# A change to a kernel

A Trainium2 kernel in raw Bass. Each change is traced through the code before it is run; then its result is given, and at the end why.

## The inputs

From the reference program:

~~~python
kernel_name = 'mk_xattn_ffn_d1_seqx_r4_ab06d1'
~~~

The reference program's inputs, by name, type and shape:

~~~text
x: float32 [4, 1024, 256]
ctx_1024: float32 [4, 64, 256]
mask_Bx1xSxS2_ik1: int32 [4, 1, 1024, 64]
L0_xattn_Wq: float32 [256, 256]
L0_xattn_bq: float32 [256]
L0_xattn_Wk: float32 [256, 16]
L0_xattn_bk: float32 [16]
L0_xattn_Wv: float32 [256, 16]
L0_xattn_bv: float32 [16]
L0_xattn_Wo: float32 [256, 256]
L0_xattn_bo: float32 [256]
L0_ffn_mix_kernel: float32 [3, 256]
L0_ffn_W1: float32 [9, 256, 64]
L0_ffn_b1: float32 [9, 64]
L0_ffn_W2: float32 [9, 64, 256]
L0_ffn_b2: float32 [9, 256]
L0_ffn_Wo1: float32 [256, 64]
L0_ffn_bo1: float32 [64]
L0_ffn_Wo2: float32 [64, 9]
L0_ffn_bo2: float32 [9]
L0_ffn_gamma: float32 [256]
L0_ffn_beta: float32 [256]
~~~

## The kernel

This version passes the check below. Parts that the changes do not touch are left out, as marked.

~~~python
from contextlib import ExitStack
import numpy as np
import concourse.bass as bass
from concourse import mybir
F32 = mybir.dt.float32
F32R = mybir.dt.float32r
BF16 = mybir.dt.bfloat16
I32 = mybir.dt.int32
ALU = mybir.AluOpType
ACT = mybir.ActivationFunctionType
AX = mybir.AxisListType
P = 128
B, S, D = 4, 1024, 256
SK = 64
H, DK = 16, 16
NPATH, DM = 9, 64
CH = 512
NJ = S // CH
# ... lines 19 to 28 left out
C_MI = C_D2 + 2 * SK
C_SM = C_MI + CH // 2
# ... lines 31 to 62 left out
def layer_program(nc, x, ctx, mask, Wq, bq, Wk, bk, Wv, bv, Wo, bo, mixk, W1, b1, W2, b2,
                  Wo1, bo1, Wo2, bo2, gamma, beta, consts, out):
    with ExitStack() as stack:
# ... lines 66 to 92 left out
        kst, ksth, kstl = sb("kst", [P, 2 * SK]), sb("ksth", [P, 2 * SK], F32R), sb("kstl", [P, 2 * SK], F32R)
# ... lines 94 to 100 left out
        mT = sb("mT", [P, NJ, CH], BF16)
# ... lines 102 to 107 left out
        qr, ql = sb("qr", [P, KD, CH], F32R), sb("ql", [P, KD, CH], F32R)
        mx = sb("mx", [P, NT, H])
        nm = sb("nm", [P, NT, 4, 2 * H], BF16)
        nmT = sb("nmT", [P, CH], BF16)
# ... lines 112 to 140 left out
        ps = stack.enter_context(nc.psum_tensor("ps", [P, 8, CH], F32))
        ident = cst[:, C_ID:C_ID + P]
        ident_b = cst[:, C_IB:C_IB + P // 2].bitcast(BF16)
        mask_ident = cst[:, C_MI:C_MI + CH // 2].bitcast(BF16)
        max_rows = cst[:, C_SM:C_SM + 2 * SK].bitcast(BF16)
        def bf16_bank(bank):
            return ps[:, bank, 0:CH // 2].bitcast(BF16)
        s_ident, s_rows, s_cst = sem("identity_loaded"), sem("score_constants_loaded"), sem("other_constants_loaded")
        s_ctx, s_wk, s_wq = sem("context_loaded"), sem("key_value_weights_loaded"), sem("wq_loaded")
        s_bq = sem("bq_loaded")
        s_wo_in, s_wf = sem("wo_loaded"), sem("ffn_weights_loaded")
        s_x = [sem(f"x_loaded{j}") for j in range(NJ)]
        s_m = [sem(f"mask_loaded{j}") for j in range(NJ)]
        s_bc32, s_bcr = sem("spread_constants_loaded"), sem("spread_constants_rounded")
        s_init = sem("memsets_done")
        s_wqh, s_wql, s_w1h, s_w1l = sem("wq_hi"), sem("wq_lo"), sem("w1_hi"), sem("w1_lo")
        s_w2h, s_w2l, s_ones = sem("w2_hi"), sem("w2_lo"), sem("b2_selector_ones")
        s_setup_pe, s_setup_v = sem("setup_products"), sem("setup_copies")
        s_km = sem("score_operands_built")
        s_ln1s, s_ln1p = sem("ln1_stats"), sem("ln1_mean_and_var")
        s_ln1v, s_ln1r, s_ln1b, s_ln1 = sem("ln1_var"), sem("ln1_rstd"), sem("ln1_bias"), sem("ln1_done")
        s_ln2s, s_ln2p = sem("ln2_stats"), sem("ln2_mean_and_var")
        s_ln2v, s_ln2r, s_ln2b, s_ln2 = sem("ln2_var"), sem("ln2_rstd"), sem("ln2_bias"), sem("ln2_done")
        s_ln3s, s_ln3p = sem("ln3_stats"), sem("ln3_mean_and_var")
        s_ln3v, s_ln3r, s_ln3 = sem("ln3_var"), sem("ln3_rstd"), sem("ln3_done")
        s_ln1d = sem("first_ln1_upper_tiles")
        s_mb, s_xb = sem("mask_bias"), sem("x_plus_bo")
        s_mTp, s_mT = sem("maskT_in_psum"), sem("maskT_copied")
        s_xTp, s_xTh, s_xTl = sem("xT_in_psum"), sem("xT_hi"), sem("xT_lo")
        s_qp, s_q, s_qr, s_ql = sem("q_in_psum"), sem("q_copied"), sem("q_rounded"), sem("q_remainder")
        s_kr = sem("keys_rounded_and_whole")
        s_sn, s_mx = sem("scores_for_max"), sem("max_taken")
        s_nmh, s_nm = sem("negmax_hi"), sem("negmax_split")
        s_nTp, s_nT = sem("negmaxT_in_psum"), sem("negmaxT_copied")
        s_st, s_e = sem("scoresT_in_psum"), sem("exp_done")
        s_o, s_dn, s_osb = sem("pv_in_psum"), sem("denominators_in_psum"), sem("pv_copied")
        s_inv, s_invh = sem("denominators_inverted"), sem("inverse_rounded")
        s_rd, s_bc, s_oT = sem("inverse_split"), sem("inverse_spread"), sem("attn_normalised")
        s_wo, s_x1 = sem("wo_in_psum"), sem("x1_done")
        s_x2p, s_x2T = sem("x2T_in_psum"), sem("x2T_copied")
        s_early1, s_early2, s_early, s_earlyh = sem("early_one_term"), sem("early_two_terms"), sem("early_mixed"), sem("early_hi")
        s_earlyl, s_edge = sem("early_lo"), sem("last_column_products")
        s_mix1, s_mix2, s_xm = sem("mix_one_term"), sem("mix_two_terms"), sem("mixed")
        s_xmh, s_xml = sem("mixed_hi"), sem("mixed_lo")
        s_f, s_fa, s_fv = sem("ffn_slot_filled"), sem("ffn_slot_read_by_act"), sem("ffn_slot_read_by_dve")
        s_th = sem("tanh_taken")
        s_gsum, s_gmax, s_gcand, s_oh = sem("gate_sum"), sem("gate_max"), sem("gate_cand"), sem("onehot")
        s_x1b, s_yg, s_yo = sem("x1_plus_beta"), sem("times_gamma"), sem("out_ready")
        s_lf, s_lfa, s_lfv = sem("last_ffn_filled"), sem("last_ffn_read_by_act"), sem("last_ffn_read_by_dve")
        s_lhh, s_lhl, s_lones = sem("last_selected_hi"), sem("last_selected_lo"), sem("last_b2_selector_ones")
        s_lyg, s_lx1b, s_lyo = sem("last_times_gamma"), sem("last_x1_plus_beta"), sem("last_out_ready")
        s_tb, s_tn, s_tg, s_ty = sem("tail_bias"), sem("tail_normalised"), sem("tail_times_gamma"), sem("tail_out_ready")
        s_xh2f, s_hh, s_hl = sem("xh2_kept"), sem("selected_hi"), sem("selected_lo")
        s_out = [sem(f"out_stored{j}") for j in range(NJ)]
        def at(b, per_row, n):
            return b * per_row + n
        xr = x.rearrange("b (j k p) d -> p b j k d", p=P, k=NT)
        outr = out.rearrange("b (j k p) d -> p b j k d", p=P, k=NT)
        mr = mask.rearrange("b o (j k p) s -> p (b o) j k s", p=P, k=NT)
        SPREAD_BANKS = (0, 1, 4, 5)
        def quarter(g):
            return slice(32 * g, 32 * g + 32)
        def half_rows(a):
            return slice(64 * a, 64 * a + 64)
        def banks_for_max(n, f):
            return (6, 2) if n and not f else (2, 4)
        def row_broadcast(vec, n, parts=P):
            return vec.rearrange("(o n) -> o n", o=1).broadcast_to([parts, n])
        HALVES = ((0, 1), (2, 3))
        LAST_GROUPS = ((0, 1), (2,), (3,))
        BEFORE_TAIL = NJ * (B - 1)
        TAIL_LN = (ln3, ln2)
        NFA, NFV, NU = NM, NM + 3, 2 * NM + 3
        class Path:
            def __init__(self, filled, read_by_act, read_by_dve, hi_done, lo_done):
                self.s_f, self.s_fa, self.s_fv, self.s_hh, self.s_hl = filled, read_by_act, read_by_dve, hi_done, lo_done
            def filled(self, b, j, use):
                return self.count(b, j, NU, self.uses.index(use) + 1)
            def read_by_act(self, b, j, n):
                return self.count(b, j, NFA, n)
            def read_by_dve(self, b, j, n):
                return self.first + self.count(b, j, NFV, n)
        class Usual(Path):
            uses = ["h0", "h4", "h1", "gate", "rep0", "h2", "h3", "rep1", "rep2", "rep3", "rep4", "w2a", "w2b"]
            by_act = [u in ("h4", "h0", "h1", "h2", "h3") for u in uses]
            w2 = HALVES
            first = 1
            def count(self, b, j, per, n):
                return at(b, NJ * per, j * per + n)
            def bank(self, j, use):
                return 6 + (j * NU + self.uses.index(use)) % 2
            def h(self, m, rows=slice(0, P)):
                return hs[rows, m, :]
            def selected(self, m, r):
                return hs[0:r, m, :] if m < 4 else h4s[0:r, :]
            def hi(self, m, r):
                return hmh[0:r, m, :]
            def lo(self, m, r):
                return hml[0:r, m, :]
            def x(self, k):
                return xh2f[:, k, :]
        class BehindSteps(Usual):
            uses = ["h0", "h4", "h1", "gate", "h2", "h3", "rep0", "rep1", "rep2", "rep3", "rep4", "w2a", "w2b"]
            by_act = [u in ("h4", "h0", "h1", "h2", "h3") for u in uses]
        class Last(Path):
            uses = ["h4", "h0", "h1", "gate", "h2", "h3", "rep0", "rep1", "rep2", "rep3", "rep4", "w2a", "w2b", "w2c"]
            banks = {"h4": 4, "h0": 0, "h1": 1, "h2": 2, "h3": 3, "gate": 5, "rep0": 0, "rep1": 1, "rep2": 2, "rep3": 3,
                     "rep4": 4, "w2a": 5, "w2b": 0, "w2c": 1}
            w2 = LAST_GROUPS
            first = 0
            def count(self, b, j, per, n):
                return n
            def bank(self, j, use):
                return self.banks[use]
            def h(self, m, rows=slice(0, P)):
                return e[rows, m, :]
            def selected(self, m, r):
                return e[0:r, m, :] if m < 4 else e[0:r, 5, :]
            def hi(self, m, r):
                return lhh[0:r, m, :] if m < 4 else xTh[0:r, 0, :]
            def lo(self, m, r):
                return qr[0:r, m, :] if m < KD else lhl[0:r, m - KD, :] if m < 4 else xTl[0:r, 0, :]
            def x(self, k):
                group = [k in tiles for tiles in self.w2].index(True)
                i = self.w2[group].index(k)
                return ps[:, self.banks[("w2a", "w2b", "w2c")[group]], i * D:(i + 1) * D]
# ... lines 267 to 273 left out
        def _(sp):
# ... lines 275 to 323 left out
            for half in range(2):
                h = slice(2 * half, 2 * half + 2)
                sp.wait_ge(s_ty, half + 1)
                sp.dma_start(outr[:, B - 1, 0, h], y[:, h, :]).then_inc(s_out[0], 16)
                sp.wait_ge(s_lyo, half + 1)
# ... lines 329 to 332 left out
        def _(pe):
# ... lines 334 to 380 left out
                pe.wait_ge(s_q, at(b, NJ * KD, j * KD))
                pe.wait_ge(s_qr, at(b, NJ, j))
                for c in range(KD):
                    if bank == 0:
                        pe.wait_ge(s_x2T, at(b, NJ * KD, (j - 2) * KD + c + 1))
                    for k in range(NT):
                        mm = nc.tensor.transpose(ps[:, bank + c, k * P:(k + 1) * P], xh1[:, k, c * P:(c + 1) * P], ident)
                    mm.then_inc(s_xTp, 1)
                if first:
                    mask_transposed(b, j, mask_bank)
            def wq(b, j, bank, first_f=False):
                pe.wait_ge(s_xTl, at(b, NJ, j + 1))
                if first_f:
                    pe.wait_ge(s_x1, at(b, 2 * NJ, 2 * j - 2))
                elif bank == 0:
                    pe.wait_ge(s_x2T, at(b, NJ * KD, (j - 1) * KD))
                for m in range(KD):
                    ms = slice(m * P, (m + 1) * P)
                    two_pass(ps[:, bank + m, :], (lambda k: wqh[:, k, ms], lambda k: wql[:, k, ms]), lambda k: xTh[:, k, :])
                    third_pass(ps[:, bank + m, :], lambda k: wqh[:, k, ms], lambda k: xTl[:, k, :]).then_inc(s_qp, 1)
            def scores_for_max(b, j, k, banks):
                if k == 0:
                    pe.wait_ge(s_qr, at(b, NJ, j + 1))
                    pe.wait_ge(s_km, at(b, 3, 1))
                    pe.wait_ge(s_mT, at(b, NJ, j + 1))
                if banks[k % 2] == 2 and k < 2:
                    pe.wait_ge(s_rd, at(b, NJ, j))
                if banks[k % 2] == 4 and k < 2:
                    pe.wait_ge(s_oT, at(b, 2 * NJ, 2 * j))
                if banks[k % 2] == 6 and k < 2:
                    pe.wait_ge(s_q, at(b, NJ * KD, (j + 1) * KD))
                if k >= 2:
                    pe.wait_ge(s_mx, at(b, NJ * NT, j * NT + k - 1))
                ks = slice(k * P, (k + 1) * P)
                bank = banks[k % 2]
                for a in range(2):
                    r = half_rows(a)
                    nc.tensor.matmul(ps[:, bank + a, :], mT[r, j, ks], mask_ident[r, :], start=True, stop=False)
                for m in range(KD):
                    for a in range(2):
                        r = half_rows(a)
                        mm = nc.tensor.matmul(ps[:, bank + a, m * 256:(m + 1) * 256], qr[r, m, ks], kmx[r, :],
                                              start=False, stop=(m == KD - 1))
                mm.then_inc(s_sn, 1)
            def negmax_transposed(b, j, bank, n):
                pe.wait_ge(s_nm, at(b, NJ, j + 1))
                if n:
                    pe.wait_ge(s_q, at(b, NJ * KD, (j + 1) * KD))
                for k in range(NT):
                    mm = nc.tensor.transpose(bf16_bank(bank)[:, k * P:(k + 1) * P], nm[:, k, :, :], ident_b)
                mm.then_inc(s_nTp, 1)
            def scores_transposed(b, j, t, front):
                if t == 0:
                    if front:
                        pe.wait_ge(s_mT, at(b, NJ, j + 2))
                    else:
                        pe.wait_ge(s_nT, at(b, NJ, j + 1))
                    pe.wait_ge(s_q, at(b, NJ * KD, (j + 1) * KD))
                    pe.wait_ge(s_km, at(b, 3, 2))
                    pe.wait_ge(s_mx, at(b, NJ * NT, (j + 1) * NT))
                for g in range(4):
                    if t and g % 2 == 0:
                        pe.wait_ge(s_e, at(b, NJ * 4, j * 4 + g // 2 + 1))
                    nc.tensor.matmul(ps[:, 2 + g, :], ksth[quarter(g), :], qr[quarter(g), t, :], start=True, stop=False)
                for g in range(4):
                    nc.tensor.matmul(ps[:, 2 + g, :], kstl[quarter(g), :], qr[quarter(g), t, :], start=False, stop=False)
# ... lines 447 to 455 stand in the diff
                    nc.tensor.matmul(ps[:, 2 + g, :], max_rows[quarter(g), t * P:(t + 1) * P], nmT[quarter(g), :],
                                     start=False, stop=True).then_inc(s_st, 1)
            def pv(b, j, front, f):
                pe.wait_ge(s_km, at(b, 3, 3))
                if front and f:
                    pe.wait_ge(s_q, at(b, NJ * KD, (j + 2) * KD))
                else:
                    pe.wait_ge(s_x2T, at(b, NJ * KD, j * KD))
                for half in range(2):
                    pe.wait_ge(s_e, at(b, NJ * 4, j * 4 + 2 * half + 2))
                    for p in range(4):
                        mm = nc.tensor.matmul(ps[32 * p:32 * p + 32, half, :], vd[:, :], e[:, 4 * half + p, :],
                                              start=True, stop=True)
                mm.then_inc(s_o, 1)
                for p in range(NPAIR):
                    for k in range(NT):
                        mm = nc.tensor.matmul(ps[32 * k:32 * k + 32, 2, 0:P], cst[:, C_E + 32 * p:C_E + 32 * p + 32],
                                              e[:, p, k * P:(k + 1) * P], start=(p == 0), stop=(p == NPAIR - 1))
                mm.then_inc(s_dn, 1)
            def spread(b, j):
                pe.wait_ge(s_rd, at(b, NJ, j + 1))
                pe.wait_ge(s_osb, at(b, NJ, j + 1))
                for c in range(KD):
                    for k in range(NT):
                        mm = nc.tensor.matmul(ps[:, SPREAD_BANKS[k], c * P:(c + 1) * P], bc[quarter(k), c, :],
                                              rDs[quarter(k), :], start=True, stop=True)
                mm.then_inc(s_bc, 1)
            def project_out(b, j, tiles):
                pe.wait_ge(s_oT, at(b, 2 * NJ, 2 * j + tiles[0] // 2 + 1))
                for k in tiles:
                    for c in range(KD):
                        mm = nc.tensor.matmul(ps[:, k // 2, (k % 2) * D:(k % 2 + 1) * D], osb[:, c, k * P:(k + 1) * P],
                                              wo[:, c, :], start=(c == 0), stop=(c == KD - 1))
                mm.then_inc(s_wo, 1)
            def t2(b, j, bank=0):
                pe.wait_ge(s_x1, at(b, 2 * NJ, 2 * (j + 1)))
                pe.wait_ge(s_ln2, at(b, NJ, j + 1))
                for c in range(KD):
                    for k in range(NT):
                        mm = nc.tensor.transpose(ps[:, bank + c, k * P:(k + 1) * P], xh2[:, j, k, c * P:(c + 1) * P], ident)
                    mm.then_inc(s_x2p, 1)
            def take_slot(b, j, use, L):
                if L is last:
                    if use == "h4":
                        pe.wait_ge(s_x2T, at(b, NJ * KD, NJ * KD))
                        pe.wait_ge(s_oT, at(b, 2 * NJ, 2 * NJ))
                    elif use[:3] == "rep":
                        pe.wait_ge(L.s_fa, min(int(use[3]) + 2, NFA))
                    elif use == "w2a":
                        pe.wait_ge(L.s_fv, 1)
                    elif use == "w2b":
                        pe.wait_ge(L.s_fv, 2)
                    elif use == "w2c":
                        pe.wait_ge(L.s_fv, 3)
                else:
                    before = j * NU + L.uses.index(use) - 2
                    if before < 0:
                        pe.wait_ge(L.s_fv, L.read_by_dve(b, 0, before + 1))
                    else:
                        act = L.by_act[before % NU]
                        reads = sum(L.by_act[i % NU] == act for i in range(before + 1))
# ... lines 517 to 535 left out
            def rep(b, j, m, L=usual):
                o = take_slot(b, j, f"rep{m}", L)
                if m == 0:
                    pe.wait_ge(s_oh, at(b, NJ, j + 1))
                for k in range(NT):
                    ks = slice(k * P, (k + 1) * P)
                    for a in range(2):
                        p = 2 * m + a
                        if p < NPATH:
                            sel = oh[:, k, p:p + 1].broadcast_to([P, DM])
                            mm = nc.tensor.matmul(o[a * DM:(a + 1) * DM, ks], sel, ident_b, start=True, stop=True)
                        else:
                            mm = nc.tensor.matmul(o[DM:, ks], oh[:, k, :], ident_b,
                                                  start=True, stop=True)
                mm.then_inc(L.s_f, 1)
            def w2_product(b, j, k, terms, L=usual):
                group = [k in tiles for tiles in L.w2].index(True)
                use, i = ("w2a", "w2b", "w2c")[group], L.w2[group].index(k)
                if i == 0 and terms == "hi":
                    take_slot(b, j, use, L)
                o = ps[:, L.bank(j, use), i * D:(i + 1) * D]
                ks = slice(k * P, (k + 1) * P)
                for m in range(NM):
                    r = rows_of(m)
                    if terms == "hi":
                        if k == 0:
                            pe.wait_ge(L.s_hh, L.count(b, j, NM, m + 1))
                        nc.tensor.matmul(o, L.hi(m, r)[:, ks], w2h[0:r, m, :], start=(m == 0), stop=False)
                        nc.tensor.matmul(o, L.hi(m, r)[:, ks], w2l[0:r, m, :], start=False, stop=False)
                    else:
                        if k == 0:
                            pe.wait_ge(L.s_hl, L.first + L.count(b, j, NM, m + 1))
                        mm = nc.tensor.matmul(o, L.lo(m, r)[:, ks], w2h[0:r, m, :], start=False, stop=(m == NM - 1))
                if k == L.w2[group][-1] and terms == "lo":
                    mm.then_inc(L.s_f, 1)
            def w2_tiles(b, j, tiles, L=usual):
                for k in tiles:
                    w2_product(b, j, k, "hi", L)
                    w2_product(b, j, k, "lo", L)
            def step(n, front, f, after, late=None):
                banks = banks_for_max(n, f)
                fb = 0 if f else 6
                if n:
                    scores_transposed(*n, 0, front)
                if late:
                    wq(*front, fb, f)
                    t2(*late, 6 if f else 0)
                    scores_transposed(*n, 1, front)
                if f:
                    w1(*f, 0)
                    w1(*f, 4)
                if n and not late:
                    scores_transposed(*n, 1, front)
                if front and not late and n != (0, 0):
                    wq(*front, fb)
                if not n:
                    values()
                if f:
                    w1(*f, 1)
                    gate(*f)
                if n:
                    pv(*n, front, f)
                if f:
                    rep(*f, 0)
                    w1(*f, 2)
                    w1(*f, 3)
                elif front:
                    scores_for_max(*front, 0, banks)
                    scores_for_max(*front, 1, banks)
                if not n:
                    t1(*after, 6, 1)
                if n:
# ... lines 608 to 617 stand in the diff
                    scores_for_max(*front, 3, banks)
                if not n:
                    wq(*after, fb)
                if n:
# ... lines 622 to 633 stand in the diff
                    w2_product(*f, 2, "hi")
                    w2_product(*f, 0, "lo")
                    w2_tiles(*f, (1,))
                    w2_product(*f, 2, "lo")
                if f and front:
                    w2_tiles(*f, (3,))
                if front:
                    negmax_transposed(*front, 3 if f else 6 if n else 0, n)
                if after and n and not f:
                    t1(*after, 6)
                if f:
                    t2(*n)
                if f and not front:
                    w2_tiles(*f, (3,))
                if after and f:
                    t1(*after, 0)
            context_transposed()
            t1(0, 0, 6)
            keys()
            pe.wait_ge(s_wqh, 1)
            pe.wait_ge(s_wql, 1)
            pe.wait_ge(s_rows, 16)
            step(None, (0, 0), None, (0, 1))
            pe.wait_ge(s_cst, 16)
            pe.wait_ge(s_bcr, 1)
            pe.wait_ge(s_wo_in, 32)
            step((0, 0), (0, 1), None, (1, 0))
            step((0, 1), (1, 0), None, (1, 1), (0, 0))
            for done in (s_w1h, s_w1l, s_w2h, s_w2l):
                pe.wait_ge(done, 1)
            for r in range(1, B - 1):
                step((r, 0), (r, 1), (r - 1, 0), (r + 1, 0), (0, 1) if r == 1 else None)
                step((r, 1), (r + 1, 0), (r - 1, 1), (r + 1, 1))
            step((B - 1, 0), (B - 1, 1), (B - 2, 0), None)
            step((B - 1, 1), None, (B - 2, 1), None)
            f0, f1 = (B - 1, 0), (B - 1, 1)
            w1(*f0, 0, behind)
            w1(*f0, 4, behind)
            w1(*f0, 1, behind)
            gate(*f0, behind)
            w1(*f0, 2, behind)
            w1(*f0, 3, behind)
            rep(*f0, 0, behind)
            rep(*f0, 1, behind)
            w1(*f1, 4, last)
            rep(*f0, 2, behind)
            w1(*f1, 0, last)
            rep(*f0, 3, behind)
            w1(*f1, 1, last)
            rep(*f0, 4, behind)
            gate(*f1, last)
            w1(*f1, 2, last)
            w1(*f1, 3, last)
            for m in range(NM):
                rep(*f1, m, last)
            w2_tiles(*f0, range(NT), behind)
            w2_tiles(*f1, range(NT), last)
        @block.scalar
        def _(act):
            def load(dst, src, s):
                act.dma_start(dst, src).then_inc(s, 16)
            load(ctx_in, ctx.rearrange("b s d -> s b d"), s_ctx)
            load(wq32, Wq.rearrange("(c p) n -> p c n", p=P), s_wq)
            load(wk[:, :, :], Wk.rearrange("(c p) n -> p c n", p=P), s_wk)
            load(wv[:, :, :], Wv.rearrange("(c p) n -> p c n", p=P), s_wk)
            load(bks[:, :], bk.rearrange("(h p o) -> h p o", h=1, o=1).broadcast_to([P // DK, DK, 1]), s_wk)
            load(bvs[:, :], row_broadcast(bv, DK), s_wk)
            load(bqs[:, :], bq.rearrange("(c p) -> p c", p=P), s_bq)
            def wq_high():
                act.wait_ge(s_wq, 16)
                nc.scalar.activation(wqh[:, :, :], wq32, ACT.Copy).then_inc(s_wqh, 1)
            def split_ffn_weights():
                act.wait_ge(s_wf, 16 * WF_LOADS)
                nc.scalar.activation(w1h[:, :, :], w1_32, ACT.Copy).then_inc(s_w1h, 1)
                nc.scalar.activation(w2h[:, 0:4, :], w2_32[:, 0:4, :], ACT.Copy)
                r = DM + NPATH
                nc.scalar.activation(w2h[0:r, 4, :], w2_32[0:r, 4, :], ACT.Copy).then_inc(s_w2h, 1)
            def mask_copy(b, j, mask_bank):
                act.wait_ge(s_mTp, at(b, NJ, j + 1))
                nc.scalar.activation(mT[:, j, :], bf16_bank(mask_bank), ACT.Copy).then_inc(s_mT, 1)
            def copies_t1(b, j, bank, first=False, mask_bank=2):
                if not first:
                    act.wait_ge(s_st, at(b, NJ * NPAIR, (j - 1) * NPAIR))
                    mask_copy(b, j, mask_bank)
                act.wait_ge(s_qp, at(b, NJ * KD, j * KD))
                for c in range(KD):
                    act.wait_ge(s_xTp, at(b, NJ * KD, j * KD + c + 1))
                    nc.scalar.activation(xTh[:, c, :], ps[:, bank + c, :], ACT.Copy).then_inc(s_xTh, 1)
                if first:
                    mask_copy(b, j, mask_bank)
            def q_copy(b, j, bank):
                if (b, j) == (0, 0):
                    act.wait_ge(s_bq, 16)
                act.wait_ge(s_st, at(b, NJ * NPAIR, j * NPAIR))
                for m in range(KD):
                    act.wait_ge(s_qp, at(b, NJ * KD, j * KD + m + 1))
                    nc.scalar.activation(q[:, m, :], ps[:, bank + m, :], ACT.Identity, bias=bqs[:, m:m + 1]).then_inc(s_q, 1)
            def q_round(b, j):
                act.wait_ge(s_q, at(b, NJ * KD, (j + 1) * KD))
                nc.scalar.activation(qr[:, :, :], q[:, :, :], ACT.Copy).then_inc(s_qr, 1)
            def maxima(b, j, bank):
                act.wait_ge(s_nTp, at(b, NJ, j + 1))
                act.wait_ge(s_st, at(b, NJ * NPAIR, j * NPAIR))
                nc.scalar.activation(nmT[:, :], bf16_bank(bank), ACT.Copy).then_inc(s_nT, 1)
            def softmax_exp(b, j, half):
                act.wait_ge(s_dn, at(b, NJ, j))
                for i in (2 * half, 2 * half + 1):
                    act.wait_ge(s_st, at(b, NJ * NPAIR, j * NPAIR + 2 * i + 2))
                    bank = 2 + 2 * (i % 2)
                    nc.scalar.activation(e[:, 2 * i:2 * i + 2, :], ps[:, bank:bank + 2, :], ACT.Exp).then_inc(s_e, 1)
            def pv_copy(b, j):
                act.wait_ge(s_o, at(b, NJ, j + 1))
                act.wait_ge(s_wo, at(b, 2 * NJ, 2 * j))
                nc.scalar.activation(osb[:, :, :], ps[:, 0:2, :], ACT.Copy).then_inc(s_osb, 1)
            def copy_t2(b, j, bank=0):
                act.wait_ge(s_xm, at(b, NJ * KD, 0))
                for c in range(KD):
                    act.wait_ge(s_x2p, at(b, NJ * KD, j * KD + c + 1))
                    nc.scalar.activation(x2T[:, c, 1 + j * CH:1 + (j + 1) * CH], ps[:, bank + c, :], ACT.Copy).then_inc(s_x2T, 1)
            def layernorm1_apply(b, j):
                act.wait_ge(s_xTp, at(b, NJ * KD, j * KD))
                act.wait_ge(s_ln1b, at(b, NJ, j + 1))
                for k in range(NT // 2 if (b, j) == (0, 0) else NT):
                    a = nc.scalar.activation(xh1[:, k, :], xin[:, j, k, :], ACT.Identity,
                                             bias=ln1[5][:, k:k + 1], scale=ln1[7][:, k:k + 1])
                a.then_inc(s_ln1, 1)
            def layernorm2_apply(b, j):
                act.wait_ge(s_ln2b, at(b, NJ, j + 1))
                for k in range(NT):
                    a = nc.scalar.activation(xh2[:, j, k, :], x1[:, j, k, :], ACT.Identity,
                                             bias=ln2[5][:, k:k + 1], scale=ln2[7][:, k:k + 1])
                a.then_inc(s_ln2, 1)
            def mixed_hi(b, j):
                for c in range(KD):
                    act.wait_ge(s_xm, at(b, NJ * KD, j * KD + c + 1))
                    nc.scalar.activation(xmh[:, c, j * CH:(j + 1) * CH], xm[:, c, :], ACT.Copy).then_inc(s_xmh, 1)
            def early_mixed_hi(b):
                for c in range(KD):
                    act.wait_ge(s_early, at(b, KD, c + 1))
                    nc.scalar.activation(xmh[:, c, 0:CH - 1], xm[:, c, 0:CH - 1], ACT.Copy).then_inc(s_earlyh, 1)
            def hidden(b, j, m, L=usual):
                act.wait_ge(L.s_f, L.filled(b, j, f"h{m}"))
                bank = L.bank(j, f"h{m}")
                if L is not last and m == 0:
                    act.wait_ge(s_hl, 1 + at(b, NJ * NM, j * NM))
                if m == 4:
                    if L is last:
                        act.wait_ge(s_dn, at(b, NJ, NJ))
                        act.wait_ge(s_f, usual.filled(b, 0, "gate"))
                    nc.scalar.activation(thT[DM:, :], ps[DM:, bank, :], ACT.Tanh, bias=b1s[DM:, 4:5]).then_inc(s_th, 1)
                    nc.scalar.activation(L.h(4, slice(0, DM)), ps[0:DM, bank, :], ACT.Identity,
                                         bias=b1s[0:DM, 4:5]).then_inc(L.s_fa, 1)
                else:
                    nc.scalar.activation(L.h(m), ps[:, bank, :], ACT.Identity, bias=b1s[:, m:m + 1]).then_inc(L.s_fa, 1)
            def keep_xh2(b, j):
                act.wait_ge(s_yg, 1 + at(b, NJ, j))
                nc.scalar.activation(xh2f[:, :, :], xh2[:, j], ACT.Copy).then_inc(s_xh2f, 1)
            def selected_hi(b, j, m, L=usual):
                act.wait_ge(L.s_fv, L.read_by_dve(b, j, m + 2))
                r = rows_of(m)
                nc.scalar.activation(L.hi(m, r), L.selected(m, r), ACT.Copy).then_inc(L.s_hh, 1)
            def step(n, front, f, after, late=None):
                if n:
                    softmax_exp(*n, 0)
                if late and f:
                    copy_t2(*late, 6)
                    softmax_exp(*n, 1)
                    q_copy(*front, 0)
                elif late:
# ... lines 803 to 850 left out
            nc.scalar.activation(tables[:, :], halfneg[:, :], ACT.Exp)
# ... lines 852 to 885 left out
            for i, half in enumerate(HALVES):
                act.wait_ge(s_tb, i + 1)
                for k in half:
# ... lines 889 to 892 left out
        def _(dve):
# ... lines 894 to 989 left out
            def q_round(b, j):
                for m in range(KD):
                    dve.wait_ge(s_q, at(b, NJ * KD, j * KD + m + 1))
                    a = v.tensor_copy(qr[:, m, :], q[:, m, :])
                a.then_inc(s_qr, 1)
            def take_max(b, j, k, banks):
                dve.wait_ge(s_sn, at(b, NJ * NT, j * NT + k + 1))
                bank = banks[k % 2]
                v.tensor_reduce(mx[:, k, :].rearrange("p (a h) -> p a h", a=2),
                                ps[:, bank:bank + 2, :].rearrange("p a (h s) -> p a h s", s=SK),
                                AX.X, ALU.max).then_inc(s_mx, 1)
# ... lines 1001 to 1015 left out
            def attn_normalise(b, j):
                dve.wait_ge(s_bc, at(b, NJ, j + 1))
                dve.wait_ge(s_osb, at(b, NJ, j + 1))
                for half in range(2):
                    h, banks = slice(2 * half * P, 2 * (half + 1) * P), slice(SPREAD_BANKS[2 * half], SPREAD_BANKS[2 * half] + 2)
                    o = osb[:, :, h].rearrange("p c (k t) -> p k c t", k=2)
                    v.tensor_tensor(o, o, ps[:, banks, 0:KD * P].rearrange("p k (c t) -> p k c t", c=KD),
                                    ALU.mult).then_inc(s_oT, 1)
            def x1_stats(b, j, half):
                c = at(b, NJ, j + 1)
                h = slice(2 * half, 2 * half + 2)
                dve.wait_ge(s_xb, c)
                dve.wait_ge(s_wo, at(b, 2 * NJ, 2 * j + half + 1))
                v.tensor_tensor(x1[:, j, h, :], ps[:, half, :].rearrange("p (k d) -> p k d", d=D), x1[:, j, h, :],
                                ALU.add).then_inc(s_x1, 1)
                dve.wait_ge(s_x1, at(b, 2 * NJ, 2 * j + half + 1))
                row_stats(lambda k: x1[:, j, k, :], ln2, (2 * half, 2 * half + 1)).then_inc(s_ln2s, 1)
                if half:
# ... lines 1034 to 1093 left out
            def select(b, j, m, L=usual):
                dve.wait_ge(L.s_fa, L.read_by_act(b, j, min(m + 2, NFA)))
                dve.wait_ge(L.s_f, L.filled(b, j, f"rep{m}"))
                r = rows_of(m)
                v.tensor_tensor(L.selected(m, r), L.h(m, slice(0, r)), ps[0:r, L.bank(j, f"rep{m}"), :],
# ... lines 1099 to 1113 left out
            def residual_row_stats(b, j, group, L=usual):
                dve.wait_ge(L.s_fv, L.read_by_dve(b, j, NFV - 1 + group))
                row_stats(L.x, TAIL_LN[L is last], L.w2[group]).then_inc(s_ln3s, 1)
            def residual_stats(b, j, half):
                c = at(b, NJ, j + 1)
                residual_row_stats(b, j, half)
                if half:
                    variance(ln3, (s_ln3s, s_ln3p, s_ln3v), c, 2 * c)
            def tail_variance(i, stats, sign=1.0):
                ln, tiles = TAIL_LN[i // 2], HALVES[i % 2]
                t = slice(tiles[0], tiles[-1] + 1)
                dve.wait_ge(s_ln3s, 2 * BEFORE_TAIL + stats)
                for k in tiles:
                    a = v.bn_aggr(ln[1][:, k, 0:2], ln[0][:, k].rearrange("p a c -> p (a c)"))
                a.then_inc(s_ln3p, 1)
                dve.wait_ge(s_ln3p, BEFORE_TAIL + i + 1)
                v.tensor_scalar(ln[3][:, t], ln[1][:, t, 0], sign, None, ALU.mult)
                v.tensor_scalar(ln[6][:, t], ln[1][:, t, 1], EPS, None, ALU.add).then_inc(s_ln3v, 1)
            def layernorm3_apply(b, j):
                c = at(b, NJ, j + 1)
                normalise(lambda k: xh2f[:, k, :], lambda k: xh2f[:, k, :], ln3, s_ln3r, s_ln3, c)
            def step(n, front, f, after, late=None):
                banks = banks_for_max(n, f)
                if after:
                    layernorm1_stats(*after)
                if n and n == (0, 0):
                    ffn_weights_lo()
                if late and f:
                    last_column(late[0])
                elif late:
                    dve.wait_ge(s_wf, 16 * WF_LOADS)
                    early_mix(late[0])
                if f and f[1] == 0:
                    second_mix(f[0])
                if f and n[1] == NJ - 1:
                    early_mix(n[0])
                if front and not f:
                    q_round(*front)
                if not n:
                    values()
                if f:
                    argmax(*f)
                    select(*f, 0)
                if n:
                    invert(*n)
                if front and not f:
                    take_max(*front, 0, banks)
                    take_max(*front, 1, banks)
                if not n:
                    x_lo(*after, 6)
                if n:
                    attn_normalise(*n)
                if f:
                    select(*f, 1)
                    select(*f, 2)
                    if front:
                        take_max(*front, 0, banks)
# ... lines 1171 to 1182 stand in the diff
                    if front:
                        take_max(*front, 2, banks)
                        take_max(*front, 3, banks)
                        split_max(*front)
                    if n:
                        x1_stats(*n, 0)
                        x1_stats(*n, 1)
                if f:
                    residual(*f, 0)
                    residual_stats(*f, 0)
                if f and not front:
                    last_column(n[0])
                if f:
                    residual(*f, 1)
                    residual_stats(*f, 1)
                if f and front and n[1] == NJ - 1:
                    last_column(n[0])
                if n and not front:
                    second_mix(n[0])
                if after and n:
                    x_lo(*after, 0 if f else 6)
                if f and front:
                    layernorm3_apply(*f)
                elif n and front:
                    layernorm2_apply(*n)
            layernorm1_stats(0, 0)
            transposed_context_copied()
            first_layernorm1_upper()
            memsets()
            key_weights_repeated()
            wq_lo()
            x_lo(0, 0, 6)
            keys()
            step(None, (0, 0), None, (0, 1))
            step((0, 0), (0, 1), None, (1, 0))
            step((0, 1), (1, 0), None, (1, 1), (0, 0))
            for r in range(1, B - 1):
                step((r, 0), (r, 1), (r - 1, 0), (r + 1, 0), (0, 1) if r == 1 else None)
                step((r, 1), (r + 1, 0), (r - 1, 1), (r + 1, 1))
            step((B - 1, 0), (B - 1, 1), (B - 2, 0), None)
            step((B - 1, 1), None, (B - 2, 1), None)
            f0, f1 = (B - 1, 0), (B - 1, 1)
            argmax(*f0, behind)
            layernorm3_apply(B - 2, 1)
            mixed_lo(*f1)
            for m in range(NM):
                select(*f0, m, behind)
            v.memset(e[DM:, 4, :], 1.0).then_inc(s_lones, 1)
            argmax(*f1, last)
            dve.wait_ge(s_lones, 1)
            for m in range(NM):
                select(*f1, m, last)
            for m in range(NM):
                last_selected_lo(*f1, m)
            for half in range(2):
                residual(*f0, half, behind)
                residual_row_stats(*f0, half, behind)
                tail_variance(half, half + 1, -1.0)
# ... lines 1241 to 1253 left out
        def _(pool):
# ... lines 1255 to 1260 left out
            def operands(b):
# ... lines 1262 to 1264 left out
                for keys in (kst, ksth):
# ... lines 1266 to 1268 left out
                g.tensor_tensor(kstl[:, :], kst[:, :], ksth[:, :].bitcast(F32), ALU.subtract).then_inc(s_km, 1)
# ... lines 1270 to 1288 left out
            def q_lo(b, j):
                pool.wait_ge(s_qr, at(b, NJ, j + 1))
                for c in range(KD):
                    g.tensor_tensor(ql[:, c, :], q[:, c, :], qr[:, c, :].bitcast(F32), ALU.subtract).then_inc(s_ql, 1)
# ... lines 1293 to 1438 left out
~~~

## The check

Each version is built for the chip and then run in the instruction-level simulator with its race detector on. The run must end, and the outputs must be finite and agree with the reference within bounds. A version can fail by a data race, a semaphore race, a deadlock, NaN or inf, wrong values, a read of memory that it has not written, or a refusal by the build. The simulator fills memory that was never written with NaN and refuses most reads of bytes that still belong to an earlier tile.

## Change 1, to the kernel above

~~~diff
--- before.py
+++ after.py
@@ -447,9 +447,10 @@
                 pe.wait_ge(s_ql, at(b, NJ * KD, j * KD + t + 1))
                 for g in range(4):
                     nc.tensor.matmul(ps[:, 2 + g, :], ksth[quarter(g), :], ql[quarter(g), t, :], start=False, stop=False)
-                for g in (0, 2, 1, 3):
-                    r = half_rows(g // 2)
-                    nc.tensor.matmul(ps[:, 2 + g, :], mask_ident[r, 0:P], mT[r, j, :], start=False, stop=False)
+                for other in range(2):
+                    for g in range(4):
+                        r = quarter(g ^ other)
+                        nc.tensor.matmul(ps[:, 2 + g, :], mask_ident[r, 0:P], mT[r, j, :], start=False, stop=False)
                 if t == 0:
                     pe.wait_ge(s_nT, at(b, NJ, j + 1))
                 for g in range(4):
@@ -608,10 +609,9 @@
                     spread(*n)
                 if f:
                     rep(*f, 1)
+                    rep(*f, 2)
                     if front:
                         scores_for_max(*front, 0, banks)
-                    rep(*f, 2)
-                    if front:
                         scores_for_max(*front, 1, banks)
                 elif front:
                     scores_for_max(*front, 2, banks)
@@ -622,12 +622,11 @@
                     project_out(*n, (0, 1))
                 if f:
                     rep(*f, 3)
-                    if front:
-                        scores_for_max(*front, 2, banks)
                     rep(*f, 4)
                 if n:
                     project_out(*n, (2, 3))
                 if f and front:
+                    scores_for_max(*front, 2, banks)
                     scores_for_max(*front, 3, banks)
                 if f:
                     w2_product(*f, 0, "hi")
@@ -1171,12 +1170,11 @@
                         take_max(*front, 1, banks)
                     select(*f, 3)
                     select(*f, 4)
-                    if front:
-                        take_max(*front, 2, banks)
                     if n:
                         x1_stats(*n, 0)
                         x1_stats(*n, 1)
                     if front:
+                        take_max(*front, 2, banks)
                         take_max(*front, 3, banks)
                         split_max(*front)
                 else:
~~~

### Trace

1. Hunks in diff order.
- H1 (PE, `scores_transposed`): the mask matmul into banks 2+g changes from four 64-row products on `half_rows(g // 2)` to eight 32-row products on `quarter(g ^ other)`. It reads `mask_ident` and `mT` and adds no wait.
- H2 (PE `step`): `rep(*f, 2)` moves ahead of `scores_for_max` k=0. Touches banks 6/7, banks 2–5, `s_f`, `s_sn`.
- H3 (PE `step`): `scores_for_max` k=2 moves behind `rep` 4 and `project_out(*n, (2, 3))`. Touches `s_mx`, `s_oT`, `s_wo`.
- H4 (DVE `step`): `take_max` k=2 moves behind both `x1_stats`. Touches `s_sn`, `s_mx`, `s_x1`.

2. H1 values. Before: g=0,1 contract rows 0–63 and g=2,3 rows 64–127. After:
- g=0: quarters 0 then 1; g=1: quarters 1 then 0.
- g=2: quarters 2 then 3; g=3: quarters 3 then 2.
Each bank receives the same 64 rows in two pieces. All carry `start=False` after the `start=True` `ksth` product over 128 partitions × 512 columns, so they accumulate. The sum is unchanged.

3. H1 legality. Both operands are bf16 and start at the same partition, 0/32/64/96, with K=32, M=128, N=512 fp32, one bank. The `max_rows[quarter(g), ...]`, `nmT[quarter(g), :]` product has that same shape. `mT` is covered by `s_mT`, waited in `scores_for_max` k=0 for that block earlier on PE.

4. H1 row tiles: can two different row tiles write one bank at once? The Trainium skill, "PSUM — Partial Sum Buffer", states that different row tiles may not access one bank simultaneously, that software must synchronise them, and that two writes from different row tiles of one tiling mode into one bank × quadrant raise the collision error. PE sequence after the change, as bank/quarter:
- `ql`: 2/0, 3/1, 4/2, 5/3
- other=0: 2/0, 3/1, 4/2, 5/3
- other=1: 2/1, 3/0, 4/3, 5/2
- `max_rows`: 2/0, 3/1, 4/2, 5/3
Bank 2 is now written by row tile 0, then tile 1, then tile 0 again, all 32-row tiles and all 128 output partitions. Before the change every 32-row write into bank 2+g came from tile g, and the mask writes were 64-row tiles of another tiling mode.

5. What separates those writes? No semaphore: the only line in between is `pe.wait_ge(s_nT, ...)` at t=0, an ACT signal that says nothing of the completion of these PE writes. The Trainium skill, "TensorE: Matmul & The Clock Gate", states that matmuls start and end in program order and that different row tiles run concurrently, starting about 4 ns apart. The pairs:
- Bank 2: 2/1 follows 3/1 on the same tile, and 2/0 ends before 3/1 ends. If a tile runs one matmul at a time, this pair is apart.
- Bank 3: 3/0 follows 2/0 on tile 0, which was issued before 3/1. Once 2/0 ends, tile 0 is free while 3/1 may still be writing. The only further link is 3/0 starting after 2/1, itself behind 3/1 on tile 1.
- Bank 5: 5/2 against 5/3 is likewise linked only through 4/3.
- Bank 4: 4/3 follows 5/3 on tile 3, which ends after 4/2.
So a chain of same-tile occupancy plus in-order start or end exists for each pair, but the Trainium skill does not say that a matmul on one tile waits for the full drain of its predecessor; it describes drain overlapping the next fill. 2/1 can start while 3/1 drains, and 3/0 starts a few ns later into bank 3. That write pair is unordered.

6. H2–H4, deadlock? PE order with f, n, front: spread, rep1, rep2, S0, S1, project_out(0,1), rep3, rep4, project_out(2,3), S2, S3, w2. DVE order: attn_normalise, select1, select2, T0, T1, select3, select4, x1_stats 0/1, T2, T3, split_max.
- rep2 shares a slot parity with `h3` two uses earlier; rep3 needs select1, rep4 needs select2, both ahead on DVE.
- select3/4 need rep3/4; x1_stats need `s_wo` 2j+1, 2j+2, both before S2.
- S2 waits `s_mx` ≥ base+1 (T0), S3 ≥ base+2 (T1).
Every wait points backwards, so no cycle forms.

7. Counts and banks. The order within `s_f` (rep0, h2, h3, rep1…rep4), `s_sn`, `s_mx` and `s_wo` is unchanged. With f, `banks` is (2, 4): S0 keeps its `s_rd` wait, S1 its `s_oT` wait; `project_out` uses banks 0/1. `negmax_transposed` into bank 3 waits `s_nm` from `split_max`, still after T3. The bodies of `split_max` and the wait in `take_slot` are left out.

8. Forecast. Values, legality and the reordering hunks close. The open item is H1: 32-row tiles of different rows write the same bank with no completion wait, first in `scores_transposed(0, 0, 0)`. The same-tile chain of step 5 may be enough to order them, which leaves a real chance of a pass. The more likely result is a PSUM bank conflict.

Verdict before the run: it fails with a data race (chance of passing: 42 in 100).

### Result

The version failed with a data race.

~~~text
PsumBankConflict: PSUM bank conflict (core 0): PE WRITE(ps) and the earlier PE WRITE(ps) both use PSUM bank 2, partitions 0-31, and nothing orders them: the earlier instruction is PE instruction #107 and engine PE is only synchronized with PE instructions through #78. PSUM collision: two Tensor Engine matmuls from different row tiles (stationary operands at SBUF partitions 0 and 32, tiling mode 32x128) write the same PSUM bank quadrant (partitions 0-127 and 0-127) without ordering. The PE array runs different row tiles of one tiling mode concurrently; on trn2 this is NRT error 1004 (PSUM_COLLISION) at 4 or more fp32 columns per matmul and silently wrong sums at 1-2 columns.
Prior Instruction I-274 :  PE Matmult out=[dt.float32@ps_set+1024:[[4096, 128], [1, 512]]] in=[dt.bfloat16@mT_set:[[1024, 32], [1, 512]], dt.bfloat16@cst_set+1152:[[2516, 32], [1, 128]]] start_tensor_calc=False stop_tensor_calc=False tile_size=(32, 128) tile_position=(0, 0) 
Current Instruction I-278 :  PE Matmult out=[dt.float32@ps_set+1024:[[4096, 128], [1, 512]]] in=[dt.bfloat16@mT_set+32768:[[1024, 32], [1, 512]], dt.bfloat16@cst_set+81664:[[2516, 32], [1, 128]]] start_tensor_calc=False stop_tensor_calc=False tile_size=(32, 128) tile_position=(32, 0) 
~~~

## Trying a fix

Steps 4 and 5 found this: #107 (I-274, row tile 0) and I-278 (row tile 32) both write bank 2, partitions 0-127. A repair needs PE completion waits after each `other` pass, since `max_rows` returns to the first tile; the 32-row products stay.

~~~diff
--- before.py
+++ after.py
@@ -169,5 +169,5 @@
         s_xTp, s_xTh, s_xTl = sem("xT_in_psum"), sem("xT_hi"), sem("xT_lo")
         s_qp, s_q, s_qr, s_ql = sem("q_in_psum"), sem("q_copied"), sem("q_rounded"), sem("q_remainder")
-        s_kr = sem("keys_rounded_and_whole")
+        s_kr, s_maskq = sem("keys_rounded_and_whole"), sem("mask_quarters_added")
         s_sn, s_mx = sem("scores_for_max"), sem("max_taken")
         s_nmh, s_nm = sem("negmax_hi"), sem("negmax_split")
@@ -451,5 +451,7 @@
                     for g in range(4):
                         r = quarter(g ^ other)
-                        nc.tensor.matmul(ps[:, 2 + g, :], mask_ident[r, 0:P], mT[r, j, :], start=False, stop=False)
+                        mm = nc.tensor.matmul(ps[:, 2 + g, :], mask_ident[r, 0:P], mT[r, j, :], start=False, stop=False)
+                    mm.then_inc(s_maskq, 1)
+                    pe.wait_ge(s_maskq, at(b, NJ * 4, j * 4 + 2 * t + other + 1))
                 if t == 0:
                     pe.wait_ge(s_nT, at(b, NJ, j + 1))
~~~

Matmuls complete in program order, so each increment on a pass's last product covers all earlier writes. The first wait orders the tile switch, the second the return for `max_rows`. Every block adds four counts, in call order with `t` 0 then 1, and no later increment precedes its wait. The new risks are the semaphore total, whose helper is left out, and a second fault hidden in the reordered steps; step 6 found no cycle there. Chance of passing: 90 in 100.

The patched version passed the check.

The run confirms that the two waits per `t` order the mask passes and that the added semaphore fits the build; the patched version was not run on a chip. The patch cures the fault and keeps the 32-row products. Each wait holds PE until the four products of its pass, one per bank, have completed. Restoring `r = half_rows(g // 2)` would need no wait but drop the split. No run tested the reordered hunks alone.

## Why change 1 failed

Different row tiles of one tiling mode run concurrently and may not write one bank quadrant unordered. The rule comes from the message, and the Trainium skill, "PSUM — Partial Sum Buffer", agrees. The products write 512 columns, so a chip is exposed too; this sequence on a chip is not run. Before the change, the 64-row mask products, one per bank, kept each bank's 32-row writes in `scores_transposed` on one row tile.

The trace in hindsight. Step 4 decided it.

Steps 5 and 8 guessed that a same-tile chain might order these writes, and step 5 suspected bank 3 more than bank 2. The result settles this for the checker: it gives no credit to that chain and stops at the first pair, in bank 2. Banks 3 to 5 were not reached in that run. Step 5 also listed only the pairs at the first tile switch; the return of each bank to its first tile for `max_rows`, which step 4 lists for bank 2, needs an order as well. Steps 6 and 7 rested partly on left-out lines (`split_max`, the wait in `take_slot`). The patched version keeps those reorderings and passes, which agrees with both steps, though no run tested them alone.

To carry over. When a matmul's contraction is split over row tiles, list bank, quadrant and row tile for every PE write in sequence. Two different row tiles of one tiling mode writing the same bank quadrant need between them a wait that passes only after the earlier matmul has completed, or an explicit drain on PE; program order and intervening matmuls of that tiling mode do not supply it.
